# A change to a kernel

A Trainium2 kernel in raw Bass. Each change is traced through the code before it is run; then its result is given, and at the end why.

## The inputs

From the reference program:

~~~python
kernel_name = 'mk_adj_resnorm_d4_adj_r2_0f46ea'
~~~

The reference program's inputs, by name, type and shape:

~~~text
x: float32 [32, 256, 128]
adj: float32 [256, 256]
L0_gnn_bias_in: float32 [256, 128]
L0_gnn_bias_out: float32 [256, 128]
L0_gnn_gate_w_in: float32 [128, 1]
L0_gnn_gate_b_in: float32 [256, 1]
L0_gnn_gate_w_out: float32 [128, 1]
L0_gnn_gate_b_out: float32 [256, 1]
L0_gnn_loop_gate: float32 [128, 1]
L1_gnn_W1: float32 [256, 128]
L1_gnn_b1: float32 [256]
L1_gnn_g1: float32 [256]
L1_gnn_be1: float32 [256]
L1_gnn_W2: float32 [128, 256]
L1_gnn_b2: float32 [128]
L1_gnn_g2: float32 [128]
L1_gnn_be2: float32 [128]
L2_gnn_W: float32 [128, 128]
L2_gnn_a: float32 [256, 1]
L3_gnn_Wg0: float32 [128, 128]
L3_gnn_bg0: float32 [128]
L3_gnn_Wg1: float32 [128, 128]
L3_gnn_bg1: float32 [128]
L3_gnn_Wih: float32 [4, 512, 128]
L3_gnn_Whh: float32 [4, 512, 128]
L3_gnn_bih: float32 [4, 512]
L3_gnn_bhh: float32 [4, 512]
~~~

## The kernel

This version passes the check below. Parts that the changes do not touch are left out, as marked.

~~~python
from contextlib import ExitStack
import concourse.bass as bass
import numpy as np
from concourse import mybir
from concourse.alu_op_type import AluOpType as ALU
F32 = mybir.dt.float32
ACT = mybir.ActivationFunctionType
AX = mybir.AxisListType
P = 128
BATCH, NODES, FEAT = 32, 256, 128
NC = NODES // P
GB = 4
GROUPS = BATCH // GB
TILES = NC * GB
COLS = GB * NODES
HID = 256
# ... lines 17 to 22 stand in the diff
STEPS = [(1, 0, 0, NODES // 2), (1, 0, NODES // 2, NODES // 2)]
for _p in range(2, SKIPS + 1):
    STEPS += [(_p, _s, 0, NODES // _p) for _s in range(_p)]
NSTEP = len(STEPS)
I, F, G, O = range(4)
def gates_of(k):
# ... lines 29 to 36 left out
EARLY = {}
_at = 0
for _name, _n in (("GW", 4), ("GBI", NC * GB * 4), ("BIO", 2 * NC * P)):
    EARLY[_name] = (_at, _n)
    _at += _n
NEARLY = _at
LATER = {}
_at = 0
for _name, _n in (("bih", 16), ("bhh", 16), ("b1", 2), ("g1", 2), ("be1", 2), ("b2", 1), ("g2", 1), ("be2", 1),
                  ("AR", P + 1), ("WTR", P), ("W1T", HID), ("W2T", HC * P), ("WX", P + 1), ("WG", 2 * P), ("BG1", P), ("bg0", 1)):
# ... lines 47 to 49 left out
def build(nc, x, xt, adj, early_in, later_in, lstm_w, out):
    ctx = ExitStack()
    with ctx:
        def sb(name, shape):
            return ctx.enter_context(nc.sbuf_tensor(name, [P] + shape, F32))
        def sem(name):
            return ctx.enter_context(nc.semaphore(name))
        def reach(eng, s, n):
            if isinstance(n, int) and n <= 0:
                return
            eng.wait_ge(s, n)
        X1 = sb("X1", [GROUPS, TILES * P])
        HB = sb("HB", [HC, GROUPS * COLS])
        O2T = HB[:, 0, :]
        late = HB[:, 1, :].rearrange("p (k n) -> p k n", k=4)
        MS, E1, E2 = (late[:, k, :].rearrange("p (t n) -> p t n", n=NODES) for k in range(3))
        PT = MS
        HS = late[:, 3, 0:2 * BANK].rearrange("p (k n) -> p k n", k=2)
# ... lines 68 to 86 stand in the diff
        V2 = Y
        WH = sb("WH", [TILES, P + 2])
# ... lines 89 to 95 stand in the diff
        ident = sb("ident", [P])
        AD = sb("AD", [2, NC, NODES])
        ADJ, ADJT = AD[:, 0], AD[:, 1]
        AHT = sb("AHT", [NC, NODES])
        SUMS = sb("SUMS", [NODES])
        ones = sb("ones", [P])
        NEG = sb("NEG", [NC, NODES])
        early = sb("early", [NEARLY])
        later = sb("later", [NLATER])
        def first(name):
            at, n = EARLY[name]
            return early[:, at:at + n]
        def rest(name):
            at, n = LATER[name]
            return later[:, at:at + n]
        GW = first("GW")
        GBI = first("GBI")
        BIO = first("BIO").rearrange("p (k c d) -> p k c d", k=2, c=NC)
        AR, WTR, W1T, WX = rest("AR"), rest("WTR"), rest("W1T"), rest("WX")
        W2T = rest("W2T").rearrange("p (c d) -> p c d", c=HC)
        WG = rest("WG").rearrange("p (k d) -> p k d", k=2)
        BG1 = rest("BG1")
        WA2 = sb("WA2", [P])
        BL = sb("BL", [SKIPS, 4])
        deg = sb("deg", [4, NC])
        dinv = sb("dinv", [NC])
# ... lines 122 to 129 stand in the diff
        BNM = sb("BNM", [HC, 2])
        STL = [sb(f"STL{k}", [TILES, 6]) for k in range(3)]
        SUM = [sb(f"SUM{k}", [TILES, 2]) for k in range(3)]
        DIF = [sb(f"DIF{k}", [TILES]) for k in range(3)]
        SQD = [sb(f"SQD{k}", [TILES]) for k in range(3)]
# ... lines 135 to 139 left out
        MM = sb("MM", [TILES])
        EB = sb("EB", [TILES])
        S4 = sb("S4", [TILES])
        RD = sb("RD", [TILES])
        PA = ctx.enter_context(nc.psum_tensor("PA", [P, 2 * BANK], F32))
# ... lines 145 to 162 stand in the diff
        bn_step, bn_var, bn_rstd, bn_ok = (sem(n) for n in ("bn_step", "bn_var", "bn_rstd", "bn_ok"))
        act_ok, out2_ps, out2_ok, out2_st = (sem(n) for n in ("act_ok", "out2_ps", "out2_ok", "out2_st"))
        (yt_ok, y_ps, z1_ok, x2t_ps, x2t_ok, s2_ps, wh_ps, wh_ok, max_ok, s4_ok, eb_a, eb_b, eb_ok, lin_ok, exps_ok,
         e_ok, et_ps, pt_ok, att_ps, rd_ok, z2_ok, sp_ps, sp_ok, y0_ps, y0_ok, h0_ok, y1_ps,
         y1_ok, h1_ps, h1_ok, ht_ps, zf_ok) = (sem(n) for n in (
# ... lines 168 to 171 left out
        g_ps, g_ok, ca_ok, cf_ok, cell_ok, tc_ok, h_ok = (
            sem(n) for n in ("g_ps", "g_ok", "ca_ok", "cf_ok", "cell_ok", "tc_ok", "h_ok"))
        def tile(buf, c, b):
            t = c * GB + b
            return buf[:, t * P:(t + 1) * P]
        def tile_of(buf, g, c, b):
            at = (c * GB + b) * P
            return buf[:, g, at:at + P]
        def turned(buf, c, b):
            at = b * NODES + c * P
            return buf[:, at:at + P]
        ORDER = [(c, b) for c in range(NC) for b in range(GB)]
        def col(name, k=0, n=1):
            at = LATER[name][0] + k
            return later[:, at:at + n]
# ... lines 187 to 198 left out
        def upto(n):
            return min(n, GROUPS)
        def slots(slot):
            for s in range(GROUPS + 3):
                slot(s, s % 2, s < GROUPS, 1 <= s < GROUPS + 1, 2 <= s < GROUPS + 2, s >= 3)
# ... lines 204 to 228 stand in the diff
            with sp.Fori(0, GROUPS // 2) as i:
# ... lines 230 to 236 stand in the diff
            pool.wait_ge(ident0, 1)
            pool.affine_select(out=ident[:], in_=ident[:], compare_op=ALU.not_equal, fill=1.0, base=0,
                               pattern=[[-1, P]], channel_multiplier=1).then_inc(ident_ok, 1)
            pool.memset(pw[:], -0.5).then_inc(exponent_ok, 1)
            pool.wait_ge(exponent_ok, 1)
            pool.wait_ge(deg_ok, 2)
            pool.tensor_tensor(dinv[:], deg[:, 3, :], pw[:, 0:NC], ALU.pow).then_inc(dinv_ok, 1)
# ... lines 244 to 268 stand in the diff
                pool.tensor_tensor(BN[:, 1 + 3 * k, 0:n], BN[:, 3 * k, 0:n], pw[:, 0:n], ALU.pow).then_inc(bn_rstd, 1)
            pool.wait_ge(yt_ok, 1)
            for g in range(1, GROUPS):
                o2 = O2T[:, g * COLS:(g + 1) * COLS]
                pool.tensor_scalar(o2, o2, BN[:, 4, 0:1], BN[:, 5, 0:1], ALU.mult, ALU.add).then_inc(yt_ok, 1)
# ... lines 274 to 280 stand in the diff
            def weights(g):
                for b in range(GB):
                    pool.wait_ge(lin_ok, GB * g + b + 1)
                    reach(pool, et_ps, GB * g)
                    pool.tensor_tensor(E1[:, b:TILES:GB], E2[:, b:TILES:GB], MS[:, 2 * b:2 * b + 2], ALU.add).then_inc(e_ok, 1)
# ... lines 286 to 295 left out
        def _(pe):
            def setup():
                pe.wait_ge(ident_ok, 1)
                pe.wait_ge(zero_ok, 2)
                for m in range(NC):
                    pe.matmul(Q[1][:, 0:NODES], ones[:], ADJT[:, m, :], start=(m == 0), stop=(m == NC - 1))
                pe.wait_ge(later_ok, 16)
                pe.matmul(Q[2][:, 0:P + 1], WTR, AR, start=True, stop=True).then_inc(setup_pe, 1)
                pe.wait_ge(setup_dve, 1)
                for c in range(NC):
                    for m in range(NC):
# ... lines 307 to 362 stand in the diff
                reach(pe, z2_ok, TILES * g)
                for c, b in ORDER:
                    at = g * COLS + b * NODES + c * P
                    mm = pe.transpose(tile(PA, c, b), O2T[:, at:at + P], ident[:])
                mm.then_inc(y_ps, 1)
            def a_turn(g):
                pe.wait_ge(ln[1]["out"], TILES * (g + 1))
                reach(pe, sp_ok, g)
                for c, b in ORDER:
                    mm = pe.transpose(turned(PA, c, b), tile(X2, c, b), ident[:])
                mm.then_inc(x2t_ps, 1)
            def a_scores(g):
                pe.wait_ge(x2t_ok, g + 1)
                reach(pe, y0_ok, g)
                for q in range(2):
                    mm = pe.matmul(PB[:, q * BANK:(q + 1) * BANK], WA2[:], X2T[:, q * BANK:(q + 1) * BANK],
                                   start=True, stop=True)
                mm.then_inc(s2_ps, 1)
            def a_project(g, c):
                if c:
                    pe.wait_ge(wh_ok, NC * g + c)
                for b in range(GB):
                    mm = pe.matmul(PA[:, b * NODES:b * NODES + P + 1], turned(X2T, c, b), WX, start=True, stop=True)
                mm.then_inc(wh_ps, 1)
            def a_turn_e(g):
                for b in range(GB):
                    pe.wait_ge(exps_ok, GB * g + b + 1)
                    if b == 0:
                        pe.wait_ge(max_ok, TILES * (g + 1))
                        reach(pe, y1_ok, g)
                    if b == 2:
                        pe.wait_ge(wh_ok, NC * (g + 1))
                        reach(pe, h1_ok, g)
                    for c in range(NC):
                        for m in range(NC):
                            at = m * NODES + c * P
                            mm = pe.transpose(AB[b][:, at:at + P], E1[:, c * GB + b, m * P:(m + 1) * P], ident[:])
                    mm.then_inc(et_ps, 1)
            def a_attend(g, batches):
                for b in batches:
                    pe.wait_ge(pt_ok, GB * g + b + 1)
                    for c in range(NC):
                        for m in range(NC):
                            mm = pe.matmul(AB[b][:, c * NODES:c * NODES + P + 2],
                                           PT[:, 2 * b + m, c * P:(c + 1) * P], WH[:, m * GB + b, :],
                                           start=(m == 0), stop=(m == NC - 1))
                    mm.then_inc(att_ps, 1)
            def a_spread0(g):
                pe.wait_ge(ln[2]["out"], TILES * (g + 1))
                pe.wait_ge(z1_ok, upto(g + 2))
                for b in range(GB):
                    for m in range(NC):
                        mm = pe.matmul(PA[:, b * NODES:(b + 1) * NODES], tile_of(X1, g, m, b), ADJT[:, m, :],
                                       start=(m == 0), stop=(m == NC - 1))
                mm.then_inc(sp_ps, 1)
            def a_weigh0(g):
                pe.wait_ge(sp_ok, g + 1)
                reach(pe, zf_ok, g - 1)
                for q in range(2):
                    mm = pe.matmul(PB[:, q * BANK:(q + 1) * BANK], WG[:, 0, :], S0T[:, q * BANK:(q + 1) * BANK],
                                   start=True, stop=True)
                mm.then_inc(y0_ps, 1)
            def a_weigh1(g):
                pe.wait_ge(h0_ok, g + 1)
                pe.wait_ge(max_ok, upto(g + 2) * TILES)
                for c, b in ORDER:
                    mm = pe.matmul(tile(PB, c, b), turned(H0T, c, b), WG[:, 1, :], start=True, stop=True)
                mm.then_inc(y1_ps, 1)
            def a_spread1(g):
                pe.wait_ge(y1_ok, g + 1)
                pe.wait_ge(wh_ok, upto(g + 2) * NC)
                for b in range(GB):
                    for m in range(NC):
                        mm = pe.matmul(PA[:, b * NODES:(b + 1) * NODES], tile(Y, m, b), ADJT[:, m, :],
                                       start=(m == 0), stop=(m == NC - 1))
                mm.then_inc(h1_ps, 1)
            def lstm_x(g, par, k):
# ... lines 440 to 444 left out
                for q in gates_of(k):
# ... lines 446 to 448 left out
                    mm = pe.matmul(steps_view(Q[q], k), WT[:, 0, (p - 1) * 4 + q, :], ht_view(par, k),
                                   start=True, stop=(s == 0))
                    if s == 0:
                        mm.then_inc(g_ps, 1)
            def lstm_h(g, k):
# ... lines 454 to 457 left out
                for q in gates_of(k):
                    pe.matmul(Q[q][:, 0:nw * GB], WT[:, 1, (p - 1) * 4 + q, :], HS[:, (k - 1) % 2, 0:nw * GB],
                              start=False, stop=True).then_inc(g_ps, 1)
            def t_turn(g, par):
                pe.wait_ge(h_ok, NSTEP * (g + 1))
                pe.wait_ge(z2_ok, upto(g + 3) * TILES)
                reach(pe, y1_ok, upto(g + 2)) if g + 3 >= GROUPS else None
                for c, b in ORDER:
                    mm = pe.transpose(tile(PB, c, b), by_batch(HT[:, par])[:, b, c * P:(c + 1) * P], ident[:])
                mm.then_inc(ht_ps, 1)
# ... lines 468 to 500 left out
                x(10)
                a_attend(s, (2, 3)) if A else None
                h(10)
            pe.wait_ge(bn_ok, 2)
            pe.wait_ge(lstm_in, 16)
# ... lines 506 to 536 stand in the diff
                    v = HB[:, h, bass.ds(g * COLS, COLS)]
                    act.activation(v, v, ACT.Relu, bias=BN[:, 2, h:h + 1], scale=BN[:, 1, h:h + 1]).then_inc(act_ok, 1)
            def a_turned(g):
                act.wait_ge(x2t_ps, g + 1)
                reach(act, wh_ps, NC * g)
                act.activation(X2T[:], PA[:], ACT.Copy).then_inc(x2t_ok, 1)
            def a_projected(g, c):
                act.wait_ge(wh_ps, NC * g + c + 1)
                reach(act, att_ps, GB * g)
                reach(act, eb_ok, g)
                act.activation(WH[:, c * GB:(c + 1) * GB, 0:P + 1],
                               PA[:].rearrange("p (b n) -> p b n", b=GB)[:, :, 0:P + 1], ACT.Copy).then_inc(wh_ok, 1)
            def a_lin(g, batches):
                act.wait_ge(s4_ok, g + 1)
                act.wait_ge(max_ok, TILES * (g + 1))
                reach(act, e_ok, GB * g)
                for b in batches:
                    for c in range(NC):
                        t = c * GB + b
                        e = act.activation(E2[:, t], MS[:, 2 * b + c], ACT.Relu, bias=S4[:, t:t + 1], scale=4.0)
                    e.then_inc(lin_ok, 1)
            def a_exps(g, batches):
                act.wait_ge(eb_ok, g + 1)
                for b in batches:
                    act.wait_ge(e_ok, GB * g + b + 1)
                    for c in range(NC):
                        t = c * GB + b
                        e = act.activation(E1[:, t], E1[:, t], ACT.Exp, bias=EB[:, t:t + 1], scale=SLOPE)
                    e.then_inc(exps_ok, 1)
            def a_spread(g):
                act.wait_ge(sp_ps, g + 1)
                reach(act, y0_ps, g)
                act.activation(S0T[:], PA[:], ACT.Copy).then_inc(sp_ok, 1)
            def a_relu(g):
                act.wait_ge(y0_ok, g + 1)
                act.activation(H0T[:], H0T[:], ACT.Relu).then_inc(h0_ok, 1)
            def lstm(g, k):
# ... lines 574 to 576 left out
                for q in gates_of(k):
                    act.wait_ge(g_ps, NGATE * g + GATE_AT[k, q] + 1)
                    reach(act, h_ok, j)
                    act.activation(TG[q][:, 0:n], Q[q][:, 0:n], ACT.Tanh, scale=0.5 if q == G else 0.25,
                                   bias=BL[:, p - 1, q:q + 1]).then_inc(g_ok, 1)
                act.wait_ge(cell_ok, j + 1)
                act.activation(TC[:, 0:n], CELL[:, 0:n], ACT.Tanh, scale=0.5).then_inc(tc_ok, 1)
# ... lines 584 to 608 left out
            slots(slot)
        @block.vector
        def _(dve):
            count = [0]
            def done(ins):
# ... lines 614 to 622 stand in the diff
                s = slice(c * P, (c + 1) * P)
                done(dve.tensor_tensor_reduce(DGS, ADJ[:, c, s], ident[:], 1.0, 0.0, ALU.mult, ALU.add, deg[:, 2, c:c + 1]))
            done(dve.tensor_reduce(deg[:, 0, :], ADJ, AX.X, ALU.add))
            done(dve.tensor_reduce(deg[:, 1, :], ADJT, AX.X, ALU.add))
            dve.tensor_tensor(deg[:, 0, :], deg[:, 0, :], deg[:, 1, :], ALU.add).then_inc(deg_ok, 1)
# ... lines 628 to 634 stand in the diff
            for c in range(NC):
                s = slice(c * P, (c + 1) * P)
                diag = dve.scalar_tensor_tensor(out=AN[:, c, s], in0=ident[:], scalar=dinv[:, c:c + 1], in1=AN[:, c, s],
                                                op0=ALU.mult, op1=ALU.add)
                if c == 0:
# ... lines 640 to 646 stand in the diff
                done(dve.tensor_scalar(BL[:, :, 0:2], BL[:, :, 0:2], 0.5, None, ALU.mult))
                done(dve.tensor_scalar(BL[:, :, 3:4], BL[:, :, 3:4], 0.5, None, ALU.mult))
                dve.wait_ge(setup_pe, 1)
                done(dve.tensor_copy(WX[:, P:P + 1], Q[2][:, 0:1]))
                done(dve.tensor_copy(SUMS[:], Q[1][:, 0:NODES]))
                done(dve.tensor_copy(WA2[:], Q[2][:, 1:P + 1]))
                dve.wait_ge(setup_pe, 2)
                done(dve.tensor_scalar(AHT[:, 0, :], PA[:, 0:NODES], dinv[:, 0:1], None, ALU.mult))
                dve.tensor_scalar(AHT[:, 1, :], PA[:, NODES:2 * NODES], dinv[:, 1:2], None, ALU.mult).then_inc(setup_dve, 1)
            def norm_stats(k, kk, z, g):
                for t in range(TILES):
                    dve.bn_stats(STL[kk][:, t, :], z[:, t * P:(t + 1) * P]).then_inc(ln[k]["stats"], 1)
                dve.wait_ge(ln[k]["stats"], TILES * (g + 1))
                dve.tensor_tensor(SUM[kk][:], STL[kk][:, :, 1:3], STL[kk][:, :, 4:6], ALU.add).then_inc(ln[k]["sum"], 1)
                dve.tensor_tensor(DIF[kk][:], STL[kk][:, :, 1], STL[kk][:, :, 4], ALU.subtract).then_inc(ln[k]["dif"], 1)
                dve.wait_ge(ln[k]["dif"], g + 1)
                dve.tensor_tensor(SQD[kk][:], DIF[kk][:], DIF[kk][:], ALU.mult).then_inc(ln[k]["sqd"], 1)
                dve.wait_ge(ln[k]["sum"], g + 1)
                dve.tensor_scalar(MEAN[kk][:], SUM[kk][:, :, 0], 0.5, None, ALU.mult).then_inc(ln[k]["mean"], 1)
                dve.wait_ge(ln[k]["sqd"], g + 1)
                dve.scalar_tensor_tensor(out=SQD[kk][:], in0=SQD[kk][:], scalar=P / 4.0, in1=SUM[kk][:, :, 1],
                                         op0=ALU.mult, op1=ALU.add).then_inc(ln[k]["m2"], 1)
                dve.wait_ge(ln[k]["m2"], g + 1)
                dve.tensor_scalar(VAR[kk][:], SQD[kk][:], 1.0 / P, EPS, ALU.mult, ALU.add).then_inc(ln[k]["var"], 1)
            def norm_apply(k, kk, z, to, g):
                dve.wait_ge(ln[k]["rstd"], g + 1)
# ... lines 673 to 719 stand in the diff
                ins.then_inc(bn_step, 1)
                dve.wait_ge(bn_step, step[0])
            def batch_norm(k, stats, n, bias, gamma, beta):
                var, rs, sh = BN[:, 3 * k, 0:n], BN[:, 3 * k + 1, 0:n], BN[:, 3 * k + 2, 0:n]
                mean = BN[:, 6, 0:n]
                for h in range(n):
                    then(dve.bn_aggr(BNM[:, h, :], stats[h]))
                then(dve.tensor_tensor(mean, BNM[:, 0:n, 0], bias, ALU.add))
                dve.tensor_scalar(var, BNM[:, 0:n, 1], EPS, None, ALU.add).then_inc(bn_var, 1)
                then(dve.tensor_tensor(sh, bias, mean, ALU.subtract))
                dve.wait_ge(bn_rstd, k + 1)
                then(dve.tensor_tensor(rs, rs, gamma, ALU.mult))
                then(dve.tensor_tensor(sh, sh, rs, ALU.mult))
                dve.tensor_tensor(sh, sh, beta, ALU.add).then_inc(bn_ok, 1)
# ... lines 734 to 746 stand in the diff
            o2 = O2T[:, 0:COLS]
            dve.tensor_scalar(o2, o2, BN[:, 4, 0:1], BN[:, 5, 0:1], ALU.mult, ALU.add).then_inc(yt_ok, 1)
            def a_sum1(g):
                dve.wait_ge(y_ps, g + 1)
                dve.tensor_tensor(Z[:], PA[:], X1[:, g, :], ALU.add).then_inc(z1_ok, 1)
                dve.wait_ge(z1_ok, g + 1)
                norm_stats(1, 0, Z, g)
            def a_max(g):
                dve.wait_ge(s2_ps, g + 1)
                reach(dve, att_ps, GB * g)
                for b in range(GB):
                    for c in range(NC):
                        t = c * GB + b
                        dve.tensor_tensor_reduce(MS[:, 2 * b + c], PB[:, b * NODES:(b + 1) * NODES], NEG[:, c], 1.0, -3e38,
                                                 ALU.add, ALU.max, MX[:, t:t + 1]).then_inc(max_ok, 1)
            def a_bias(g):
# ... lines 763 to 765 left out
                reach(dve, lin_ok, GB * g)
                dve.tensor_scalar(S4[:], s1, 4.0, None, ALU.mult).then_inc(s4_ok, 1)
                dve.tensor_tensor(ZM[:], MX[:], s1, ALU.add).then_inc(eb_a, 1)
                dve.wait_ge(eb_a, g + 1)
                dve.scalar_tensor_tensor(out=MM[:], in0=ZM[:], scalar=SLOPE, in1=ZM[:], op0=ALU.mult, op1=ALU.max).then_inc(eb_b, 1)
                dve.wait_ge(eb_b, g + 1)
                reach(dve, exps_ok, GB * g)
                dve.scalar_tensor_tensor(out=EB[:], in0=s1, scalar=SLOPE, in1=MM[:], op0=ALU.mult,
# ... lines 774 to 778 left out
            def a_sum2(g, batches):
                for b in batches:
# ... lines 781 to 783 left out
                    for c in range(NC):
                        dve.scalar_tensor_tensor(out=tile(Z2, c, b), in0=AB[b][:, c * NODES:c * NODES + P],
                                                 scalar=RD[:, 2 * b + c:2 * b + c + 1], in1=tile(X2, c, b),
                                                 op0=ALU.mult, op1=ALU.add).then_inc(z2_ok, 1)
            def a_norm2(g):
                dve.wait_ge(z2_ok, TILES * (g + 1))
                norm_stats(2, 1, Z2, g)
            def a_biased0(g):
                dve.wait_ge(y0_ps, g + 1)
                reach(dve, y1_ps, g)
                dve.scalar_tensor_tensor(out=H0T[:].rearrange("p (b n) -> p b n", b=GB),
                                         in0=SUMS[:].unsqueeze(1).broadcast_to([P, GB, NODES]), scalar=rest("bg0"),
                                         in1=PB[:].rearrange("p (b n) -> p b n", b=GB),
                                         op0=ALU.mult, op1=ALU.add).then_inc(y0_ok, 1)
            def a_biased1(g):
                dve.wait_ge(y1_ps, g + 1)
                reach(dve, h1_ps, g)
                dve.tensor_tensor(Y[:].rearrange("p (t d) -> p t d", d=P), PB[:].rearrange("p (t d) -> p t d", d=P),
                                  BG1.unsqueeze(1).broadcast_to([P, TILES, P]), ALU.add).then_inc(y1_ok, 1)
            def a_hidden(g, par):
                dve.wait_ge(h1_ps, g + 1)
                reach(dve, ht_ps, g - 1)
                dve.tensor_scalar(by_batch(HT[:, par]), PA[:].rearrange("p (b n) -> p b n", b=GB), 0.0, 2.0,
                                  ALU.max, ALU.mult).then_inc(h1_ok, 1)
            def lstm(g, par, k):
# ... lines 809 to 815 left out
                dve.scalar_tensor_tensor(out=target[:, 0:n], in0=TG[I][:, 0:n], scalar=1.0, in1=TG[G][:, 0:n],
                                         op0=ALU.add, op1=ALU.mult).then_inc(cell_ok if s == 0 else ca_ok, 1)
                if s > 0:
# ... lines 819 to 821 left out
                    dve.scalar_tensor_tensor(out=CF[:, 0:n], in0=TG[F][:, 0:n], scalar=1.0, in1=CELL[:, 0:n],
                                             op0=ALU.add, op1=ALU.mult).then_inc(cf_ok, 1)
                    dve.wait_ge(ca_ok, f)
                    dve.wait_ge(cf_ok, f)
                    dve.scalar_tensor_tensor(out=CELL[:, 0:n], in0=CF[:, 0:n], scalar=0.5, in1=CA[:, 0:n],
                                             op0=ALU.mult, op1=ALU.add).then_inc(cell_ok, 1)
# ... lines 828 to 833 left out
                dve.scalar_tensor_tensor(out=to, in0=steps_view(TG[O], k), scalar=1.0, in1=steps_view(TC, k),
                                         op0=ALU.add, op1=ALU.mult).then_inc(h_ok, 1)
            def t_sum(g):
                dve.wait_ge(ht_ps, g + 1)
                reach(dve, ln[3]["out"], TILES * g)
                dve.scalar_tensor_tensor(out=ZF[:], in0=PB[:], scalar=0.5, in1=X1[:, g, :], op0=ALU.mult,
                                         op1=ALU.add).then_inc(zf_ok, 1)
# ... lines 841 to 843 left out
            def slot(s, par, A, B, L, T):
                def cell(k):
                    lstm(s - 2, par, k) if L else None
                norm_apply(2, 1, Z2, X1[:, s - 1], s - 1) if B else None
# ... lines 848 to 850 left out
                norm_apply(1, 0, Z, X2, s) if A else None
# ... lines 852 to 865 left out
                cell(8)
                a_weights(s, (2, 3)) if A else None
                cell(9)
                a_sum2(s, (0, 1)) if A else None
                cell(10)
# ... lines 871 to 878 stand in the diff
           L1_gnn_g2, L1_gnn_be2, L2_gnn_W, L2_gnn_a, L3_gnn_Wg0, L3_gnn_bg0, L3_gnn_Wg1, L3_gnn_bg1, L3_gnn_Wih,
           L3_gnn_Whh, L3_gnn_bih, L3_gnn_bhh):
    import concourse.bacc as bacc
    from concourse.bass_utils import run_bass_kernel_spmd
    def columns(v, n):
# ... lines 884 to 886 left out
    xs = np.asarray(x).reshape(GROUPS, GB, NC, P, FEAT)
    adj = np.asarray(adj)
    none = np.zeros((P, 1), np.float32)
    spread = np.stack([nodes(L0_gnn_gate_b_in)[:, :, 0], nodes(L0_gnn_gate_b_out)[:, :, 0]], axis=-1)
    gbi = np.zeros((P, NC, GB, 4), np.float32)
    gbi[:, :, :, 0:2] = spread[:, :, None, :]
    early = [L0_gnn_gate_w_in, L0_gnn_gate_w_out, L0_gnn_loop_gate, none, gbi.reshape(P, -1),
             nodes(L0_gnn_bias_in).reshape(P, -1), nodes(L0_gnn_bias_out).reshape(P, -1)]
    later = [columns(L3_gnn_bih, 16), columns(L3_gnn_bhh, 16), columns(L1_gnn_b1, 2), columns(L1_gnn_g1, 2),
             columns(L1_gnn_be1, 2), columns(L1_gnn_b2, 1), columns(L1_gnn_g2, 1), columns(L1_gnn_be2, 1),
             np.asarray(L2_gnn_a)[0:P], np.broadcast_to(np.asarray(L2_gnn_a)[P:2 * P], (P, P)), np.asarray(L2_gnn_W).T,
             np.asarray(L1_gnn_W1).T, np.asarray(L1_gnn_W2).T.reshape(HC, P, P).transpose(1, 0, 2).reshape(P, -1),
             L2_gnn_W, none, L3_gnn_Wg0, L3_gnn_Wg1,
             np.broadcast_to(np.asarray(L3_gnn_bg1), (P, P)), columns(L3_gnn_bg0, 1)]
    arrays = {
        "in_x": xs.transpose(0, 3, 2, 1, 4).reshape(GROUPS, P, -1),
        "in_xt": np.asarray(x).reshape(GROUPS, GB, NODES, FEAT).transpose(0, 3, 1, 2).reshape(GROUPS, P, -1),
        "in_adj": np.stack([nodes(adj), nodes(adj.T)], axis=1),
        "in_early": np.concatenate([np.asarray(v) for v in early], axis=1),
# ... lines 906 to 911 left out
    args.append(nc.dram_tensor("out_0", (GROUPS, P, TILES * P), F32, kind="ExternalOutput").ap())
    build(nc, *args)
    r = run_bass_kernel_spmd(nc, [arrays], core_ids=[0])
    out = np.asarray(r.results[0]["out_0"]).reshape(GROUPS, P, NC, GB, FEAT)
    return np.ascontiguousarray(out.transpose(0, 3, 2, 1, 4)).reshape(BATCH, NODES, FEAT)
~~~

## The check

Each version is built for the chip and then run in the instruction-level simulator with its race detector on. The run must end, and the outputs must be finite and agree with the reference within bounds. A version can fail by a data race, a semaphore race, a deadlock, NaN or inf, wrong values, a read of memory that it has not written, or a refusal by the build. The simulator fills memory that was never written with NaN and refuses most reads of bytes that still belong to an earlier tile. The race detector takes semaphore waits and drains, with what follows from them, as order. Queue order serves between TensorE's matmuls and transposes, except in the row-tile case below; on another engine it does not order a compute instruction's write after an earlier compute instruction's read, whatever the distance. It also counts as data races, when nothing orders them, two engines on one PSUM bank and 32-partition quadrant, reads included; two matmuls from different row tiles of one tiling mode into one bank and quadrant; and two Pool instructions in which different Q7 cores both read or both write the same 16 partitions, the cores being counted from each operand's start partition. A wait on an engine's compute instruction covers its earlier compute instructions. Most reads of SBUF or PSUM bytes last written under another tensor's name are refused, padding included.

## Change 1, to the kernel above

~~~diff
--- before.py
+++ after.py
@@ -17,6 +17,7 @@
 HC = HID // P
 BANK = 512
 SKIPS = 4
+NX = 4
 EPS = 1e-5
 SLOPE = 0.2
 MASKED = -1e30
@@ -68,19 +69,19 @@
         ZF = late[:, 3, 2 * BANK:4 * BANK]
         AN = late[:, 0, 0:BANK].rearrange("p (c n) -> p c n", c=NC)
         DGS = late[:, 2, 0:P]
-        two_a = sb("two_a", [2, TILES * P])
-        XIN = two_a
-        Z2 = two_a[:, 0]
-        two_b = sb("two_b", [2, TILES * P])
-        X1S = OUT = two_b
+        four = sb("four", [NX, TILES * P])
+        XIN = four
+        Z2 = four[:, 0]
+        OUT = four[:, 2:4]
         one_a = sb("one_a", [COLS])
-        X2T = one_a
         one_b = sb("one_b", [COLS])
         AG = S0T = one_b
         one_c = sb("one_c", [COLS])
         U = one_c
         one_d = sb("one_d", [COLS])
-        V = H0T = one_d
+        H0T = one_d
+        X2T = one_a
+        V = [one_d, one_a]
         Z = sb("Z", [TILES * P])
         X2 = sb("X2", [TILES * P])
         Y = sb("Y", [TILES * P])
@@ -89,7 +90,7 @@
         HT = sb("HT", [2, COLS])
         raw = sb("raw", [8, BANK])
         raw_f = raw[:]
-        XT = raw[:, 0:4, :].rearrange("p (k r) n -> p k (r n)", k=2)
+        XT = raw[:].rearrange("p (k r) n -> p k (r n)", k=NX)
         TG = [raw_f[:, q, :] for q in range(4)]
         TC, CA, CF, CELL = (raw_f[:, 4 + q, :] for q in range(4))
         WT = sb("WT", [2, SKIPS * 4, P])
@@ -122,8 +123,8 @@
         pw = sb("pw", [8])
         GZ = sb("GZ", [TILES, 4])
         GT = sb("GT", [TILES, 4])
-        GG = sb("GG", [TILES, 4])
-        GS = sb("GS", [TILES])
+        GG = [sb(f"GG{k}", [TILES, 4]) for k in range(2)]
+        GS = [sb(f"GS{k}", [TILES]) for k in range(2)]
         ST1 = sb("ST1", [HC, GROUPS * 2, 6])
         ST2 = sb("ST2", [GROUPS * 2, 6])
         BN = sb("BN", [8, HC])
@@ -145,18 +146,18 @@
         PB = ctx.enter_context(nc.psum_tensor("PB", [P, 2 * BANK], F32))
         Q = [ctx.enter_context(nc.psum_tensor(f"Q{k}", [P, BANK], F32)) for k in range(4)]
         AB = [PB[:, 0:BANK], PB[:, BANK:], PA[:, 0:BANK], PA[:, BANK:]]
-        (adj_in, early_ok, later_ok, lstm_in, x_in0, x_in1, sent0, sent1,
+        (adj_in, early_ok, later_ok, lstm_in, sent0, sent1,
          ident0, ident_ok, exponent_ok, zero_ok, masks_ok) = (sem(n) for n in (
-             "adj_in", "early_ok", "later_ok", "lstm_in", "x_in0", "x_in1", "sent0", "sent1", "ident0", "ident_ok", "exponent_ok", "zero_ok", "masks_ok"))
-        x_in = [x_in0, x_in1]
+             "adj_in", "early_ok", "later_ok", "lstm_in", "sent0", "sent1", "ident0", "ident_ok", "exponent_ok", "zero_ok", "masks_ok"))
+        x_in = [sem(f"x_in{k}") for k in range(NX)]
+        xt_in = [sem(f"xt_in{k}") for k in range(NX)]
         sent = [sent0, sent1]
-        KEPT = 16 * GROUPS // 2
         setup_pe, setup_dve, setup_step, deg_ok, dinv_ok = (
             sem(n) for n in ("setup_pe", "setup_dve", "setup_step", "deg_ok", "dinv_ok"))
         gate_ps, gate_z, gate_t, gate_g, gate_s = (
             sem(n) for n in ("gate_ps", "gate_z", "gate_t", "gate_g", "gate_s"))
-        agg0_ps, loop_ok, bias_a, bias_b, bias_ok, mix1, mix2, mix3 = (
-            sem(n) for n in ("agg0_ps", "loop_ok", "bias_a", "bias_b", "bias_ok", "mix1", "mix2", "mix3"))
+        agg0_ps, loop_ok, bias_a, bias_b, bias_ok, both_ok, mix1, mix3 = (
+            sem(n) for n in ("agg0_ps", "loop_ok", "bias_a", "bias_b", "bias_ok", "both_ok", "mix1", "mix3"))
         ln = [{s: sem(f"ln{k}_{s}") for s in ("stats", "sum", "dif", "sqd", "mean", "m2", "var", "rstd", "out")} for k in range(4)]
         agg1_ps, agg1_ok, hid_ps, hid_ok, hid_st = (
             sem(n) for n in ("agg1_ps", "agg1_ok", "hid_ps", "hid_ok", "hid_st"))
@@ -204,25 +205,26 @@
         block = ctx.enter_context(nc.Block())
         @block.sync
         def _(sp):
-            def load(g, par):
-                reach(sp, mix3, g - 1)
-                sp.dma_start(XIN[:, par], x[g]).then_inc(x_in[par], 16)
-                sp.dma_start(XT[:, par], xt[g]).then_inc(x_in[par], 16)
-            def keep(g, par):
-                sp.wait_ge(ln[0]["out"], TILES * (g + 1))
-                sp.dma_start(X1[:, g, :], X1S[:, par]).then_inc(sent[par], 16)
+            def load_xt(g):
+                sp.dma_start(XT[:, g % NX], xt[g]).then_inc(xt_in[g % NX], 16)
+            def load_x(g):
+                sp.dma_start(XIN[:, g % NX], x[g]).then_inc(x_in[g % NX], 16)
+            sp.dma_start(early[:], early_in).then_inc(early_ok, 16)
+            load_xt(0)
             sp.dma_start(AD[:], adj).then_inc(adj_in, 16)
-            load(0, 0)
-            sp.dma_start(early[:], early_in).then_inc(early_ok, 16)
+            load_x(0)
+            load_xt(1)
             sp.dma_start(later[:], later_in).then_inc(later_ok, 16)
-            load(1, 1)
+            load_x(1)
+            for g in range(2, NX):
+                load_xt(g)
+                load_x(g)
+            for g in range(NX, GROUPS):
+                sp.wait_ge(gate_ps, g - NX + 1)
+                load_xt(g)
+                sp.wait_ge(mix3, g - NX + 1)
+                load_x(g)
             sp.dma_start(WT[:], lstm_w).then_inc(lstm_in, 16)
-            with sp.Fori(0, GROUPS // 2 - 1) as i:
-                for par in range(2):
-                    keep(i * 2 + par, par)
-                    load(i * 2 + par + 2, par)
-            keep(GROUPS - 2, 0)
-            keep(GROUPS - 1, 1)
             def store(g, par):
                 sp.wait_ge(ln[3]["out"], TILES * (g + 1))
                 sp.dma_start(out[g], OUT[:, par]).then_inc(sent[par], 16)
@@ -230,7 +232,7 @@
                 for par in range(2):
                     store(i * 2 + par, par)
             for par in range(2):
-                sp.wait_ge(sent[par], KEPT + 16 * GROUPS // 2)
+                sp.wait_ge(sent[par], 16 * GROUPS // 2)
         @block.gpsimd
         def _(pool):
             pool.memset(ident[:], 0.0).then_inc(ident0, 1)
@@ -244,25 +246,33 @@
             def rstd(k, kk, g):
                 pool.wait_ge(ln[k]["var"], g + 1)
                 pool.tensor_tensor(RSD[kk][:], VAR[kk][:], pw[:], ALU.pow).then_inc(ln[k]["rstd"], 1)
-            def block0(g):
+            def biases(g):
                 def wide(k):
                     return BIO[:, k].unsqueeze(2).broadcast_to([P, NC, GB, P])
                 def gate(k):
-                    return GG[:, :, k:k + 1].rearrange("p (c b) q -> p c b q", c=NC).broadcast_to([P, NC, GB, P])
+                    return GG[g % 2][:, :, k:k + 1].rearrange("p (c b) q -> p c b q", c=NC).broadcast_to([P, NC, GB, P])
                 pool.wait_ge(gate_g, g + 1)
-                reach(pool, mix2, g)
-                v = V[:].rearrange("p (c b d) -> p c b d", c=NC, b=GB)
+                reach(pool, mix1, TILES * (g - 1))
+                v = V[g % 2][:].rearrange("p (c b d) -> p c b d", c=NC, b=GB)
                 v2 = V2[:].rearrange("p (c b d) -> p c b d", c=NC, b=GB)
                 pool.tensor_tensor(v, wide(0), gate(0), ALU.mult).then_inc(bias_a, 1)
                 pool.tensor_tensor(v2, wide(1), gate(1), ALU.mult).then_inc(bias_b, 1)
                 pool.wait_ge(bias_a, g + 1)
                 pool.wait_ge(bias_b, g + 1)
-                pool.tensor_tensor(V[:], V[:], V2[:], ALU.add).then_inc(bias_ok, 1)
+                pool.tensor_tensor(V[g % 2][:], V[g % 2][:], V2[:], ALU.add).then_inc(bias_ok, 1)
+            def with_loop(g):
+                pool.wait_ge(bias_ok, g + 1)
+                pool.wait_ge(loop_ok, TILES * (g + 1))
+                pool.tensor_tensor(V[g % 2][:], V[g % 2][:], U[:], ALU.add).then_inc(both_ok, 1)
+            pool.wait_ge(early_ok, 16)
+            biases(0)
+            with_loop(0)
+            for g in range(GROUPS):
+                if g + 1 < GROUPS:
+                    biases(g + 1)
                 rstd(0, 0, g)
-            pool.wait_ge(early_ok, 16)
-            block0(0)
-            with pool.Fori(1, GROUPS) as g:
-                block0(g)
+                if g + 1 < GROUPS:
+                    with_loop(g + 1)
             for k in range(2):
                 pool.wait_ge(bn_var, k + 1)
                 n = HC if k == 0 else 1
@@ -274,7 +284,7 @@
             def tail(g, par):
                 rstd(3, 2, g)
                 pool.wait_ge(ln[3]["rstd"], g + 1)
-                pool.wait_ge(sent[par], KEPT + (g - par) * 8)
+                reach(pool, sent[par], (g - par) * 8)
                 for t in range(TILES):
                     pool.tensor_scalar(OUT[:, par, t * P:(t + 1) * P], ZF[:, t * P:(t + 1) * P], MEAN[2][:, t:t + 1],
                                        RSD[2][:, t:t + 1], ALU.subtract, ALU.mult).then_inc(ln[3]["out"], 1)
@@ -307,56 +317,64 @@
                         mm = pe.transpose(PA[:, m * NODES + c * P:m * NODES + (c + 1) * P], AN[:, c, m * P:(m + 1) * P], ident[:])
                 mm.then_inc(setup_pe, 1)
             pe.wait_ge(adj_in, 16)
-            def block0(g, par):
-                pe.wait_ge(x_in[par], (g - par) * 16 + 32)
+            def gates(g):
+                pe.wait_ge(xt_in[g % NX], 16 * (g // NX + 1))
+                if g == 0:
+                    pe.wait_ge(early_ok, 16)
+                reach(pe, gate_z, g)
+                for c, b in ORDER:
+                    at = (c * GB + b) * 4
+                    mm = pe.matmul(Q[3][:, at:at + 4], turned(XT[:, g % NX], c, b), GW, start=True, stop=True)
+                mm.then_inc(gate_ps, 1)
+            def neighbours(g):
+                pe.wait_ge(x_in[g % NX], 16 * (g // NX + 1))
                 reach(pe, mix1, TILES * g)
                 for n in range(NC):
                     for m in range(NC):
                         mm = pe.matmul(PB[:, n * BANK:(n + 1) * BANK], ADJT[:, m, n * P:(n + 1) * P],
-                                       XIN[:, par, m * BANK:(m + 1) * BANK], start=(m == 0), stop=(m == NC - 1))
+                                       XIN[:, g % NX, m * BANK:(m + 1) * BANK], start=(m == 0), stop=(m == NC - 1))
                 mm.then_inc(agg0_ps, 1)
-                if isinstance(g, int) and g == 0:
-                    pe.wait_ge(early_ok, 16)
-                reach(pe, gate_z, g)
-                for c, b in ORDER:
-                    t = c * GB + b
-                    mm = pe.matmul(Q[3][:, t * 4:t * 4 + 4], turned(XT[:, par], c, b), GW, start=True, stop=True)
-                mm.then_inc(gate_ps, 1)
-            def block1(g, par):
+            def spread(g):
                 pe.wait_ge(ln[0]["out"], TILES * (g + 1))
-                if isinstance(g, int) and g == 0:
+                if g == 0:
                     pe.wait_ge(setup_dve, 2)
+                reach(pe, agg1_ok, g)
                 for b in range(GB):
                     for m in range(NC):
-                        mm = pe.matmul(PA[:, b * NODES:(b + 1) * NODES], tile(X1S[:, par], m, b), AHT[:, m, :],
+                        mm = pe.matmul(PA[:, b * NODES:(b + 1) * NODES], tile_of(X1, g, m, b), AHT[:, m, :],
                                        start=(m == 0), stop=(m == NC - 1))
                 mm.then_inc(agg1_ps, 1)
+            def widen(g):
                 pe.wait_ge(agg1_ok, g + 1)
                 for r in range(4):
                     q, h = divmod(r, HC)
-                    reach(pe, hid_ok, 4 * g + max(r - 1, 0))
-                    pe.matmul(Q[r % 2][:], W1T[:, h * P:(h + 1) * P], AG[:, q * BANK:(q + 1) * BANK],
+                    n = 4 * g + r
+                    reach(pe, hid_ok, n - 2)
+                    pe.matmul(Q[n % 3][:], W1T[:, h * P:(h + 1) * P], AG[:, q * BANK:(q + 1) * BANK],
                               start=True, stop=True).then_inc(hid_ps, 1)
-            block0(0, 0)
+            gates(0)
+            pe.wait_ge(adj_in, 16)
+            neighbours(0)
+            gates(1)
             setup()
-            block0(1, 1)
-            block1(0, 0)
-            with pe.Fori(1, GROUPS // 2) as i:
-                for par in range(2):
-                    block0(i * 2 + par, par)
-                    block1(i * 2 + par - 1, 1 - par)
-            block1(GROUPS - 1, 1)
+            gates(2)
+            for g in range(1, GROUPS + 1):
+                if g < GROUPS:
+                    neighbours(g)
+                spread(g - 1)
+                if g + 2 < GROUPS:
+                    gates(g + 2)
+                widen(g - 1)
             pe.wait_ge(hid_ok, 4 * GROUPS)
             def output1(g):
                 pe.wait_ge(act_ok, 2 * (g + 1))
                 for q in range(2):
-                    reach(pe, out2_ok, 2 * g)
+                    reach(pe, out2_ok, 2 * (g - 2) + q + 1)
                     for h in range(HC):
-                        mm = pe.matmul(Q[q][:], W2T[:, h, :], HB[:, h, bass.ds(g * COLS + q * BANK, BANK)],
+                        mm = pe.matmul(Q[2 * (g % 2) + q][:], W2T[:, h, :], HB[:, h, g * COLS + q * BANK:g * COLS + (q + 1) * BANK],
                                        start=(h == 0), stop=(h == HC - 1))
                     mm.then_inc(out2_ps, 1)
-            output1(0)
-            with pe.Fori(1, GROUPS) as g:
+            for g in range(GROUPS):
                 output1(g)
             def a_residual(g):
                 pe.wait_ge(yt_ok, g + 1)
@@ -506,31 +524,36 @@
             slots(slot)
         @block.scalar
         def _(act):
-            def block0(g, par):
+            def squash(g):
                 act.wait_ge(gate_z, g + 1)
                 act.activation(GT[:], GZ[:], ACT.Tanh, scale=0.5).then_inc(gate_t, 1)
+            def loops(g):
                 act.wait_ge(gate_g, g + 1)
-                reach(act, mix1, TILES * g)
+                reach(act, both_ok, g)
+                act.wait_ge(x_in[g % NX], 16 * (g // NX + 1))
                 for c, b in ORDER:
                     t = c * GB + b
-                    act.activation(tile(U, c, b), tile(XIN[:, par], c, b), ACT.Copy,
-                                   scale=GG[:, t, 2:3]).then_inc(loop_ok, 1)
-            def block1(g):
+                    act.activation(tile(U, c, b), tile(XIN[:, g % NX], c, b), ACT.Copy,
+                                   scale=GG[g % 2][:, t, 2:3]).then_inc(loop_ok, 1)
+            def hidden(g):
                 act.wait_ge(agg1_ps, g + 1)
                 reach(act, hid_ps, 4 * g)
                 act.activation(AG[:], PA[:], ACT.Copy).then_inc(agg1_ok, 1)
                 for r in range(4):
                     q, h = divmod(r, HC)
-                    act.wait_ge(hid_ps, 4 * g + r + 1)
-                    act.activation(HB[:, h, bass.ds(g * COLS + q * BANK, BANK)], Q[r % 2][:], ACT.Copy).then_inc(hid_ok, 1)
-            block0(0, 0)
-            block0(1, 1)
-            block1(0)
-            with act.Fori(1, GROUPS // 2) as i:
-                for par in range(2):
-                    block0(i * 2 + par, par)
-                    block1(i * 2 + par - 1)
-            block1(GROUPS - 1)
+                    n = 4 * g + r
+                    act.wait_ge(hid_ps, n + 1)
+                    act.activation(HB[:, h, g * COLS + q * BANK:g * COLS + (q + 1) * BANK], Q[n % 3][:], ACT.Copy).then_inc(hid_ok, 1)
+            squash(0)
+            loops(0)
+            squash(1)
+            for g in range(GROUPS + 1):
+                if g + 1 < GROUPS:
+                    loops(g + 1)
+                if g >= 1:
+                    hidden(g - 1)
+                if g + 2 < GROUPS:
+                    squash(g + 2)
             act.wait_ge(bn_ok, 1)
             with act.Fori(0, GROUPS) as g:
                 for h in range(HC):
@@ -614,9 +637,24 @@
                 count[0] += 1
                 ins.then_inc(setup_step, 1)
                 dve.wait_ge(setup_step, count[0])
+            def gate_sum(g):
+                dve.wait_ge(gate_ps, g + 1)
+                if g == 0:
+                    dve.wait_ge(early_ok, 16)
+                reach(dve, gate_t, g)
+                dve.tensor_tensor(GZ[:].rearrange("p t q -> p (t q)"), Q[3][:, 0:TILES * 4],
+                                  GBI, ALU.add).then_inc(gate_z, 1)
+            def gate_out(g):
+                dve.wait_ge(gate_t, g + 1)
+                reach(dve, loop_ok, TILES * (g - 1))
+                reach(dve, bias_b, g - 1)
+                dve.tensor_scalar(GG[g % 2][:], GT[:], 0.5, 0.5, ALU.mult, ALU.add).then_inc(gate_g, 1)
+                dve.wait_ge(gate_g, g + 1)
+                dve.tensor_tensor(GS[g % 2][:], GG[g % 2][:, :, 0], GG[g % 2][:, :, 1], ALU.add).then_inc(gate_s, 1)
             dve.memset(WH[:], 1.0).then_inc(zero_ok, 1)
             dve.memset(ones[:], 1.0).then_inc(zero_ok, 1)
             dve.wait_ge(zero_ok, 2)
+            gate_sum(0)
             dve.wait_ge(adj_in, 16)
             dve.wait_ge(ident_ok, 1)
             for c in range(NC):
@@ -628,7 +666,9 @@
             dve.wait_ge(deg_ok, 1)
             dve.scalar_tensor_tensor(out=deg[:, 3, :], in0=deg[:, 0, :], scalar=1.0, in1=deg[:, 2, :],
                                      op0=ALU.add, op1=ALU.subtract).then_inc(deg_ok, 1)
+            gate_out(0)
             dve.tensor_scalar(NEG[:], ADJ, 0.0, MASKED, ALU.is_equal, ALU.mult).then_inc(masks_ok, 1)
+            gate_sum(1)
             dve.wait_ge(dinv_ok, 1)
             for c in range(NC):
                 done(dve.tensor_scalar(AN[:, c, :], ADJ[:, c, :], dinv[:, c:c + 1], None, ALU.mult))
@@ -640,7 +680,6 @@
                     done(diag)
                 else:
                     diag.then_inc(setup_dve, 1)
-            dve.wait_ge(early_ok, 16)
             def setup_late():
                 dve.wait_ge(later_ok, 16)
                 done(dve.tensor_tensor(BL[:].rearrange("p k q -> p (k q)"), col("bih", 0, 16), col("bhh", 0, 16), ALU.add))
@@ -673,47 +712,37 @@
                 for t in range(TILES):
                     dve.tensor_scalar(to[:, t * P:(t + 1) * P], z[:, t * P:(t + 1) * P], MEAN[kk][:, t:t + 1],
                                       RSD[kk][:, t:t + 1], ALU.subtract, ALU.mult).then_inc(ln[k]["out"], 1)
-            def block0(g, par):
-                dve.wait_ge(gate_ps, g + 1)
-                dve.tensor_tensor(GZ[:].rearrange("p t q -> p (t q)"), Q[3][:, 0:TILES * 4],
-                                  GBI, ALU.add).then_inc(gate_z, 1)
-                dve.wait_ge(gate_t, g + 1)
-                reach(dve, loop_ok, TILES * g)
-                reach(dve, bias_b, g)
-                dve.tensor_scalar(GG[:], GT[:], 0.5, 0.5, ALU.mult, ALU.add).then_inc(gate_g, 1)
-                dve.wait_ge(gate_g, g + 1)
-                dve.tensor_tensor(GS[:], GG[:, :, 0], GG[:, :, 1], ALU.add).then_inc(gate_s, 1)
+            def mix(g):
                 dve.wait_ge(gate_s, g + 1)
                 dve.wait_ge(agg0_ps, g + 1)
+                dve.wait_ge(both_ok, g + 1)
+                reach(dve, ln[0]["out"], TILES * g)
                 for t in range(TILES):
-                    dve.wait_ge(loop_ok, TILES * g + t + 1)
-                    dve.scalar_tensor_tensor(out=Z[:, t * P:(t + 1) * P], in0=PB[:, t * P:(t + 1) * P], scalar=GS[:, t:t + 1],
-                                             in1=U[:, t * P:(t + 1) * P], op0=ALU.mult, op1=ALU.add).then_inc(mix1, 1)
+                    dve.scalar_tensor_tensor(out=Z[:, t * P:(t + 1) * P], in0=PB[:, t * P:(t + 1) * P], scalar=GS[g % 2][:, t:t + 1],
+                                             in1=V[g % 2][:, t * P:(t + 1) * P], op0=ALU.mult, op1=ALU.add).then_inc(mix1, 1)
                 dve.wait_ge(mix1, TILES * (g + 1))
-                dve.wait_ge(bias_ok, g + 1)
-                dve.tensor_tensor(Z[:], Z[:], V[:], ALU.add).then_inc(mix2, 1)
-                dve.wait_ge(mix2, g + 1)
-                dve.scalar_tensor_tensor(out=Z[:], in0=Z[:], scalar=0.0, in1=XIN[:, par], op0=ALU.max,
+                dve.scalar_tensor_tensor(out=Z[:], in0=Z[:], scalar=0.0, in1=XIN[:, g % NX], op0=ALU.max,
                                          op1=ALU.add).then_inc(mix3, 1)
                 dve.wait_ge(mix3, g + 1)
                 norm_stats(0, 0, Z, g)
-                reach(dve, agg1_ps, g - 1)
-                reach(dve, sent[par], (g - par) * 8)
-                norm_apply(0, 0, Z, X1S[:, par], g)
-            def block1(g):
+            def hidden_stats(g):
                 for r in range(4):
                     q, h = divmod(r, HC)
                     dve.wait_ge(hid_ok, 4 * g + r + 1)
-                    dve.bn_stats(ST1[:, h, bass.ds(g * 2 + q, 1), :].rearrange("p a s -> p (a s)"), HB[:, h, bass.ds(g * COLS + q * BANK, BANK)]).then_inc(hid_st, 1)
-            block0(0, 0)
-            setup_late()
-            block0(1, 1)
-            block1(0)
-            with dve.Fori(1, GROUPS // 2) as i:
-                for par in range(2):
-                    block0(i * 2 + par, par)
-                    block1(i * 2 + par - 1)
-            block1(GROUPS - 1)
+                    dve.bn_stats(ST1[:, h, g * 2 + q, :], HB[:, h, g * COLS + q * BANK:g * COLS + (q + 1) * BANK]).then_inc(hid_st, 1)
+            for g in range(GROUPS):
+                if g + 1 < GROUPS:
+                    gate_out(g + 1)
+                mix(g)
+                if g == 0:
+                    setup_late()
+                if g >= 2:
+                    hidden_stats(g - 2)
+                if g + 2 < GROUPS:
+                    gate_sum(g + 2)
+                norm_apply(0, 0, Z, X1[:, g], g)
+            hidden_stats(GROUPS - 2)
+            hidden_stats(GROUPS - 1)
             step = [0]
             def then(ins):
                 step[0] += 1
@@ -734,13 +763,12 @@
             dve.wait_ge(hid_st, 4 * GROUPS)
             batch_norm(0, [ST1[:, h].rearrange("p a s -> p (a s)") for h in range(HC)], HC,
                        col("b1", 0, 2), col("g1", 0, 2), col("be1", 0, 2))
-            with dve.Fori(0, GROUPS) as g:
+            for g in range(GROUPS):
                 for q in range(2):
+                    src = Q[2 * (g % 2) + q]
                     dve.wait_ge(out2_ps, 2 * g + 1 + q)
-                    dve.tensor_copy(O2T[:, bass.ds(g * COLS + q * BANK, BANK)], Q[q][:]).then_inc(out2_ok, 1)
-                for q in range(2):
-                    dve.wait_ge(out2_ok, 2 * g + 1 + q)
-                    dve.bn_stats(ST2[:, bass.ds(g * 2 + q, 1), :].rearrange("p a s -> p (a s)"), O2T[:, bass.ds(g * COLS + q * BANK, BANK)]).then_inc(out2_st, 1)
+                    dve.bn_stats(ST2[:, g * 2 + q, :], src[:]).then_inc(out2_st, 1)
+                    dve.tensor_copy(O2T[:, g * COLS + q * BANK:g * COLS + (q + 1) * BANK], src[:]).then_inc(out2_ok, 1)
             dve.wait_ge(out2_st, 2 * GROUPS)
             batch_norm(1, [ST2[:].rearrange("p a s -> p (a s)")], 1, col("b2"), col("g2"), col("be2"))
             dve.wait_ge(bn_ok, 2)
@@ -871,8 +899,6 @@
                 if A:
                     a_sum2(s, (2, 3))
                     a_norm2(s)
-            for par in range(2):
-                dve.wait_ge(sent[par], KEPT)
             slots(slot)
 def kernel(x, adj, L0_gnn_bias_in, L0_gnn_bias_out, L0_gnn_gate_w_in, L0_gnn_gate_b_in, L0_gnn_gate_w_out,
            L0_gnn_gate_b_out, L0_gnn_loop_gate, L1_gnn_W1, L1_gnn_b1, L1_gnn_g1, L1_gnn_be1, L1_gnn_W2, L1_gnn_b2,
~~~

### Trace

1. The diff, in order.
 - Constants: NX = 4.
 - SBUF: `four` replaces `two_a`/`two_b`. XIN has four slots, Z2 is slot 0 and OUT is slots 2-3. V becomes `[one_d, one_a]`, shared later with H0T/X2T. XT covers all eight rows of `raw`. GG and GS are doubled.
 - Semaphores: `x_in[4]`, `xt_in[4]` and `both_ok` are new; `mix2` and KEPT go.
 - SP: loads are unrolled, and the copies into X1 are removed.
 - Pool: `biases`, `with_loop`, and tail's wait on `sent`.
 - PE: `gates`, `neighbours`, `spread`, `widen` (Q[n%3]) and `output1` (Q[0..3]).
 - ACT: `squash`, `loops`, `hidden`.
 - DVE: `gate_sum`, `gate_out`, `mix`, `hidden_stats`, X1 written directly, `bn_stats` from PSUM, and the last `sent` wait removed.

2. Space. `four` is 16384 bytes, the same as the two old 8192-byte tensors. GG adds 128 bytes and GS 32. The large printed tensors total 188480 (X1, HB, four, the four `one_*`, Z, X2, Y, WH, HT, raw, WT). The middle ones (ident, AD, AHT, SUMS, ones, NEG, early, later, WA2) add 18240 and the small ones about 3032, giving 209752. The names in lines 135-139 are a few [TILES] statistics. The Trainium skill's SBUF page gives about 208 KiB usable, 212992 bytes, so some 3 KB remains. XT needs 4×1024 = 8×512 elements, which is exactly `raw`.

3. Can a load overwrite a slot still in use? `load_xt(4)` waits `gate_ps >= 1`, which is `gates(0)`, the only reader of XT slot 0. `load_x(4)` waits `mix3 >= 1`. XIN slot 0 is read by `neighbours(0)`, `loops(0)` and the mix3 instruction. `mix(0)` waits `agg0_ps >= 1` and `both_ok >= 1`, and `both_ok` follows `loop_ok >= 8`, so all three are covered. The last, `load_x(7)`, waits `mix3 >= 4`, group 3, same slot. Each slot semaphore reaches 16 and then 32. The second DMA is issued only after a consumer of the first has waited, so no wait can be met by mixed increments.

4. DVE reads XIN without waiting on `x_in`. The chain x_in → ACT `loops` → `loop_ok` → Pool → `both_ok` → DVE supplies that order.

5. Gates. GZ is rewritten after `gate_t >= g`. Q[3] is rewritten after `gate_z >= g`. `squash(g)` overwrites GT after `gate_z >= g+1`; DVE issues `gate_out(g-1)` before `gate_sum(g)` (0, 0, 1 in setup, then out(g+1), sum(g+2)), and a wait on a compute instruction covers earlier compute instructions of its engine. GBI is first read after `early_ok`.

6. GG[g%2] at g=2: `gate_out(2)` waits `loop_ok >= 8` and `bias_b >= 1`, so group 0's readers on ACT and Pool are finished, and DVE's own read for GS is covered by `mix(0)`'s wait on `gate_s`; the bias_a read is earlier on Pool. GS[0] was read by `mix(0)`, whose `mix1 >= 8` DVE itself waited. At g=7 the counts are 48 and 6, meaning groups 0-5. Covered.

7. V, V2 and U. `biases(2)` writes V[0] after `mix1 >= 8`, so `mix(0)` has read it. V2 is rewritten by `biases(g+1)`. Is the earlier read ordered on Pool, where queue order would not serve? `with_loop(g)` stands before it and waits `bias_ok >= g+1`, whose instruction is that read. `loops(g)` rewrites U after `both_ok >= g`. Closed.

8. Z and the statistics. `mix(g)` waits `ln[0]["out"] >= 8g` before rewriting Z, so `norm_apply(g-1)` has finished with Z, MEAN and RSD. In-place steps wait `mix1` and then `mix3`. VAR was read by Pool before `rstd`, which DVE waited. PB is rewritten by `neighbours(g)` after `mix1 >= 8g`.

9. Does start-up lock? PE: gates(0), neighbours(0), gates(1) needing gate_z 1, then setup needing setup_dve 1. DVE: sum(0), degrees, out(0) needing gate_t 1 from squash(0), sum(1) needing gate_ps 2 from gates(1), then AN and setup_dve 1. Pool posts dinv before `biases(0)`. PE's gates(2) needs gate_z 2, already given. DVE iteration 0: out(1) needs gate_t 2, mix(0), `setup_late` needing setup_pe 2, sum(2) needing gate_ps 3. Every one precedes its waiter.

10. A middle trip, g=3. DVE out(4) needs gate_t 5, from squash(4) in ACT iteration 2 after hidden(1). That needs spread(1) and widen(1) of PE iteration 2, which need norm_apply(1) and gate_z 4 (sum(3), DVE iteration 1). ACT loops(4) needs gate_g 5, just posted, and both_ok 4 from Pool iteration 2. Pool biases(4) needs mix1 24, from mix(2). sum(5) needs gate_ps 6, from gates(5) in PE iteration 3 after neighbours(3) (mix1 24) and spread(2) (agg1_ok 2, ACT iteration 2). `hidden_stats(1)` needs hid_ok 8, also from there. No cycle. Last trip: PE iteration 8 runs spread(7) and widen(7), ACT iteration 8 hidden(7), and DVE then takes groups 6 and 7.

11. `widen`: n=3 reuses Q[0] after `hid_ok >= 1`, and n=31 reuses Q[1] after 29, meaning n=28 has been copied. Setup's Q[1] and Q[2] were read before setup_dve 2, which `spread(0)` waits on. AG is rewritten after `hid_ps >= 4g`, PA after `agg1_ok >= g`. AN shares HB[:,1,0:512], first overwritten by hidden(0), after PE's transposes and agg1_ps.

12. `output1`: g=2, q=0 waits `out2_ok >= 1`; g=7, q=1 waits 12, the copy of group 5. The out2_ok copy follows `bn_stats` on DVE, so both reads of the bank are finished. The copy overwrites HB[:,0] for that half after `out2_ps`, which follows both h matmuls. PSUM reads by VectorE are legal under the skill's PSUM page. `out2_st >= 16` does not cover the very last copy; is O2T read too early? DVE's own next read is group 0, which is covered. Pool starts group 1 after `yt_ok >= 1`, posted by a later DVE instruction, so that copy is covered too. The same wait protects Q[3] before the LSTM matmuls.

13. Later reuse. Z2, OUT, X2T, H0T and TG alias buffers whose last readers lie before `bn_ok`/`yt_ok`. X1 is now written by `norm_apply` under its own name before PE and `a_sum1` read it, so removing the `sent` waits loses no producer. `sent` now counts stores only: tail g=2 needs 16, g=6 needs 48, the end 64 = 4×16. Consistent. The body of slot calls is partly left out; the printed indices are Python integers.

14. Weighing: no fault stands. The riskiest new access is Pool's rewrite of V[g%2] and V2 a group ahead; `reach(pool, mix1, TILES * (g - 1))` and `pool.wait_ge(bias_ok, g + 1)` close it. The forecast is a pass, with residual risk in the long wait chains.

Verdict before the run: it passes the check (chance of passing: 88 in 100).

### Result

The version passed the check. It also gave the right result on a Trainium2 chip.

## Why change 1 passed

A near version failed with a data race:

~~~text
PsumBankConflict: PSUM bank conflict (core 0): DVE READ(Q3) and the earlier PE WRITE(Q3) both use PSUM bank 7, partitions 0-31, and nothing orders them: the earlier instruction is PE instruction #16 and engine DVE is only synchronized with PE instructions through #8.
Prior Instruction I-469 :  PE Matmult out=[dt.float32@Q3_set+60:[[512, 128], [1, 4]]] in=[dt.float32@early_set:[[548, 128], [1, 4]], dt.float32@raw_set+1920:[[4096, 128], [1, 128]]] start_tensor_calc=True stop_tensor_calc=True tile_size=(128, 128) tile_position=(0, 0)  update:S[gate_ps]++1
[cut]
~~~

From that version to this one:

~~~diff
--- before.py
+++ after.py
@@ -322,7 +322,7 @@
                 if g == 0:
                     pe.wait_ge(early_ok, 16)
-                reach(pe, gate_z, g - 1)
+                reach(pe, gate_z, g)
                 for c, b in ORDER:
-                    at = (g % 2) * TILES * 4 + (c * GB + b) * 4
+                    at = (c * GB + b) * 4
                     mm = pe.matmul(Q[3][:, at:at + 4], turned(XT[:, g % NX], c, b), GW, start=True, stop=True)
                 mm.then_inc(gate_ps, 1)
@@ -355,6 +355,6 @@
             gates(0)
             pe.wait_ge(adj_in, 16)
+            neighbours(0)
             gates(1)
-            neighbours(0)
             setup()
             gates(2)
@@ -643,6 +643,5 @@
                     dve.wait_ge(early_ok, 16)
                 reach(dve, gate_t, g)
-                at = (g % 2) * TILES * 4
-                dve.tensor_tensor(GZ[:].rearrange("p t q -> p (t q)"), Q[3][:, at:at + TILES * 4],
+                dve.tensor_tensor(GZ[:].rearrange("p t q -> p (t q)"), Q[3][:, 0:TILES * 4],
                                   GBI, ALU.add).then_inc(gate_z, 1)
             def gate_out(g):
@@ -718,4 +717,5 @@
                 dve.wait_ge(agg0_ps, g + 1)
                 dve.wait_ge(both_ok, g + 1)
+                reach(dve, ln[0]["out"], TILES * g)
                 for t in range(TILES):
                     dve.scalar_tensor_tensor(out=Z[:, t * P:(t + 1) * P], in0=PB[:, t * P:(t + 1) * P], scalar=GS[g % 2][:, t:t + 1],
~~~

`Q[3]` is one PSUM bank. PE's `gates(g)` writes columns 0-31 of it and DVE's `gate_sum(g)` reads them. PE runs ahead: between `gates(0)` and `gates(1)` stand only `adj_in` and `neighbours(0)`, and neither waits for DVE's read. What keeps this right is `reach(pe, gate_z, g)`: `gates(1)` needs `gate_z` 1, which `gate_sum(0)` raises on completing its read.

The near version alternated columns by `at = (g % 2) * TILES * 4 + ...` and waited only `gate_z >= g - 1`, so `gates(1)` waited for nothing from DVE. The message names that pair's write exactly: `Q3_set+60` is 32 + 28, the last tile of group 1, and `raw_set+1920` is 1024 + 768 + 128, XT slot 1. With `gates(1)` directly after `gates(0)`, it is PE #16, while DVE's `gate_ps` wait covers #8. The reader is `gate_sum(0)`, since `gate_sum(1)` first waits `gate_ps` 2, which covers #16; the part of the message shown gives no id for it.

Disjoint columns do not help. The deciding rule is in the message ("bank 7, partitions 0-31, and nothing orders them") and in the Trainium skill's PSUM page: two engines on one bank and quadrant collide, reads included, even at disjoint columns. Once the wait is `gate_z >= g`, a second set of 32 columns buys nothing.

The trace in hindsight. Step 5 decided the place the near version broke: "Q[3] is rewritten after `gate_z >= g`." It gives the right wait but does not say that the hazard is per bank, so that other columns would not have been safe either. Step 14 named V and V2 as the riskiest access; the near run points at `Q[3]`.

The recount agrees: 188480 + 18240 + 3032 = 209752 bytes, `widen` waits 1 and 29, `output1` waits 1 and 12, tail waits 16 and 48.

Step 2 left the statistics in lines 135-139 open and step 13 the slot bodies; the build and the run settle both for this version, and the chip result was right.

To carry over. When a PE producer is let run a group ahead of a VectorE reader of PSUM, check the wait by bank and 32-partition quadrant: alternating columns inside one bank is not a double buffer.
